# A change to a kernel

A Trainium2 kernel in Tile for eight cores. Each change is traced through the code before it is run; then its result is given, and at the end why.

## The inputs

From the reference program:

~~~python
kernel_name = 'mk_conv_preact_d1_conv_nchw128_fff1d3'
_drawn_inputs = setup_float32
def setup_float32(seed: int = 0):
    np.random.seed(seed)
    _w = jnp.asarray
    def _rec_inputs():
        import jax
        import jax.numpy as jnp
        _gk = jax.random.key(0)
        x = -0.0003972 + 0.9999 * jax.random.normal(jax.random.fold_in(_gk, 1), (64, 128, 64, 25), jnp.float32)
        return x
    x = _rec_inputs()
    def _L0_conv_setup():
        import jax, jax.numpy as jnp
        import numpy as np
        N_HEAD = 8
        key = jax.random.key(0)
        ks = jax.random.split(key, 5)
        N, C, T, V = (64, 128, 64, 25)
        x = jax.random.normal(ks[0], (N, C, T, V), dtype=jnp.float32)
        Wa = jax.random.normal(ks[1], (C, C), dtype=jnp.float32) * (1.0 / np.sqrt(C))
        ba = jax.random.normal(ks[2], (C,), dtype=jnp.float32) * 0.01
        Wp = jax.random.normal(ks[3], (C, C), dtype=jnp.float32) * (1.0 / np.sqrt(C))
        bp = jax.random.normal(ks[4], (C,), dtype=jnp.float32) * 0.01
        temp = jnp.ones((N_HEAD, 1), dtype=jnp.float32)
        denom_bias = jnp.zeros((N_HEAD, 1, 1), dtype=jnp.float32)
        return {'x': x, 'Wa': Wa, 'ba': ba, 'Wp': Wp, 'bp': bp, 'temp': temp, 'denom_bias': denom_bias}
    _L0_conv_all = _L0_conv_setup()
    _L0_conv_in = {k: v for k, v in _L0_conv_all.items() if k in ('Wa', 'ba', 'Wp', 'bp', 'temp', 'denom_bias', )}
    del _L0_conv_all
    return {
        "x": x,
        "L0_conv_Wa": _L0_conv_in["Wa"],
        "L0_conv_ba": _L0_conv_in["ba"],
        "L0_conv_Wp": _L0_conv_in["Wp"],
        "L0_conv_bp": _L0_conv_in["bp"],
        "L0_conv_temp": _L0_conv_in["temp"],
        "L0_conv_denom_bias": _L0_conv_in["denom_bias"],
    }
def setup_float32(seed=0):
    import zlib
    import numpy as np
    out = dict(_drawn_inputs(seed))
    spreads = {'L0_conv_temp': (1.0, 0.6), 'L0_conv_denom_bias': (0.0, 2.0)}
    factors = {'L0_conv_Wa': 25.622, 'L0_conv_ba': 200.0, 'L0_conv_Wp': 25.876, 'L0_conv_bp': 8.0}
    for name, (base, spread) in spreads.items():
        noise = np.random.default_rng([zlib.crc32(name.encode()), seed]).standard_normal(out[name].shape)
        drawn = base * np.exp(spread * noise) if base else spread * noise
        out[name] = jnp.asarray(drawn.astype(out[name].dtype))
    for name, factor in factors.items():
        out[name] = (out[name] * factor).astype(out[name].dtype)
    return out
def setup_inputs():
    return {k: jnp.asarray(v).astype(jnp.bfloat16) for k, v in setup_float32(0).items()}
~~~

## The kernel

This version passes the check below.

~~~python
import numpy as np
import ml_dtypes
from concourse import mybir, bass
from concourse.libnrt import PhysicalAddress, get_dma_mask_from_physical, logical_to_physical_core_id
BF = mybir.dt.bfloat16
F32 = mybir.dt.float32
F16 = mybir.dt.float16
A = mybir.AluOpType
AF = mybir.ActivationFunctionType
AX = mybir.AxisListType.X
EPS_DEN = 1e-8
NB = 13
T = 1600
HALF = [(0, 7), (7, 13)]
LO = [0, 896]
LEN = [896, 704]
RING = 4
P = 9.5
W0, W1, T0, TOT1, C0, C1, SM0, TOT2, D0, D1, O0, X0 = 4, 1.5, 6, 9.5, 10.5, 1.5, 14, 21, 22.5, 1.5, 26, 30
def input_shard_spec():
    return {"x": (("core_a", "core_b", "hbm"), None, None, None)}
def blk_tokens(b):
    return (1472, 1600) if b == 12 else (128 * b, 128 * b + 128)
def const_bf16():
    i = np.arange(128)
    eye = np.eye(128)
    tri = (i[:, None] <= i[None, :]).astype(np.float32)
    late = (i[:, None] >= 64).astype(np.float32)
    head = (i[:, None] // 16 == np.arange(8)[None, :]).astype(np.float32)
    oneh = np.zeros((128, 12, 12))
    for b in range(12):
        oneh[:, b, b] = 1
    cols = [eye, tri, tri * late, np.ones((128, 128)), np.ones((128, 128)) * late, head, oneh.reshape(128, 144)]
    return np.concatenate(cols, axis=1).astype(ml_dtypes.bfloat16)
def const_carry():
    cm = np.zeros((44, T), np.float32)
    t = np.arange(T)
    for k in range(12):
        cm[k] = cm[32 + k] = t >= 128 * (k + 1)
    return cm.astype(ml_dtypes.bfloat16)
def const_select():
    m = np.zeros((NB, 8, NB, 8, 16), np.float32)
    for b in range(NB):
        for h in range(8):
            m[b, h, b, h] = -1.0
    return m.reshape(104, NB * 128).astype(np.float16)
def const_f32():
    i = np.arange(128)
    eye = np.eye(128)
    avg = (i[:, None] // 4 == i[None, :] // 4) * 0.25
    return np.concatenate([eye, avg, np.ones((128, 128))], axis=1).astype(np.float32)
def kernel(tc, ins, outs):
    nc = tc.nc
    ctx = nc.allow_low_precision(reason="bf16 operands of fp32 accumulations")
    with ctx:
        _kernel(tc, nc, ins, outs)
def _kernel(tc, nc, ins, outs):
    V, S, G, PE = nc.vector, nc.scalar, nc.gpsimd, nc.tensor
    xv = ins["x"].rearrange("n c t v -> n c (t v)")
    ov = outs[0].rearrange("n c t v -> n c (t v)")
    cb_d = nc.inline_tensor(const_bf16(), name="cb_d")
    sel_d = nc.inline_tensor(const_select(), name="sel_d")
    cc_d = nc.inline_tensor(const_carry(), name="cc_d")
    cf_d = nc.inline_tensor(const_f32(), name="cf_d")
    with tc.sbuf_pool(name="const", bufs=1) as cp, \
            tc.sbuf_pool(name="land", bufs=1) as lp, \
            tc.sbuf_pool(name="work", bufs=2) as wp, \
            tc.psum_pool(name="big", bufs=3) as bigp, \
            tc.psum_pool(name="sm", bufs=2) as smp:
        S.preload_act_table_set("natural_log_exp_and_others")
        xs = [cp.tile([128, T], BF, name=f"x{s}") for s in range(8)]
        land = [lp.tile([128, 7, T], BF, name=f"land{k}") for k in range(RING)]
        cb = cp.tile([128, 5 * 128 + 152], BF, name="cb")
        cf = cp.tile([128, 384], F32, name="cf")
        cm = cp.tile([44, T], BF, name="cm")
        sel = cp.tile([104, NB, 128], F16, name="sel")
        wa_n = cp.tile([128, 128], BF, name="wa_n")
        wp_n = cp.tile([128, 128], BF, name="wp_n")
        vec = cp.tile([128, 2], BF, name="vec")
        tmpb = cp.tile([128, 8], BF, name="tmpb")
        nc.sync.dma_start(out=xs[0][:], in_=xv[0])
        nc.scalar.dma_start(out=cf[:], in_=cf_d[:])
        nc.scalar.dma_start(out=cb[:], in_=cb_d[:])
        nc.sync.dma_start(out=wa_n[:], in_=ins["L0_conv_Wa"][:, :])
        nc.sync.dma_start(out=wp_n[:], in_=ins["L0_conv_Wp"][:, :])
        nc.sync.dma_start(out=vec[:, 0:1], in_=ins["L0_conv_ba"][:].unsqueeze(1))
        nc.sync.dma_start(out=vec[:, 1:2], in_=ins["L0_conv_bp"][:].unsqueeze(1))
        nc.sync.dma_start(out=tmpb[:], in_=ins["L0_conv_temp"][:, :].rearrange("h o -> o h").to_broadcast([128, 8]))
        nc.scalar.dma_start(out=cm[:], in_=cc_d[:])
        nc.scalar.dma_start(out=sel[:], in_=sel_d[:].rearrange("k (b c) -> k b c", c=128))
        for s in range(1, 8):
            nc.sync.dma_start(out=xs[s][:], in_=xv[s])
        eye, tri, tri12, ones, ones64 = (cb[:, 128 * k:128 * k + 128] for k in range(5))
        oneh = cb[:, 648:792]
        eyef, avgf, onesf = (cf[:, 128 * k:128 * k + 128] for k in range(3))
        waT = cp.tile([128, 128], BF, name="waT")
        wpT = cp.tile([128, 128], BF, name="wpT")
        tb = cp.tile([128, 8], BF, name="tb")
        bias = cp.tile([128, 2], F32, name="bias")
        t0 = smp.tile([128, 1024], BF, name="T", tag="s")
        PE.transpose(t0[:, 0:128], wa_n[:], eye)
        PE.transpose(t0[:, 128:256], wp_n[:], eye)
        V.tensor_copy(out=waT[:], in_=t0[:, 0:128])
        V.tensor_scalar(out=wpT[:], in0=t0[:, 128:256], scalar1=-1.0, scalar2=None, op0=A.mult)
        V.tensor_tensor(out=tb[:], in0=tmpb[:], in1=cb[:, 640:648], op=A.mult)
        V.tensor_copy(out=bias[:, 1:2], in_=vec[:, 1:2])
        s0 = smp.tile([128, 512], F32, name="sm", tag="s")
        PE.matmul(s0[:, 0:1], lhsT=waT[:], rhs=vec[:, 1:2], start=True, stop=True)
        V.tensor_tensor(out=bias[:, 0:1], in0=vec[:, 0:1], in1=s0[:, 0:1], op=A.subtract)
        crs = [cp.tile([44, 128], BF, name=f"cr{k}") for k in range(4)]
        for c in crs:
            V.memset(c[:], 0.0)
        def norm(s):
            st = wp.tile([128, 4, 6], F32, name="st")
            mv = wp.tile([128, 2], F32, name="mv")
            for k in range(4):
                V.bn_stats(out=st[:, k], in_=xs[s][:, 400 * k:400 * k + 400])
            V.bn_aggr(out=mv[:], in_=st[:])
            V.scalar_tensor_tensor(out=mv[:, 1:2], in0=mv[:, 0:1], scalar=mv[:, 0:1], in1=mv[:, 1:2],
                                   op0=A.mult, op1=A.add)
            p = smp.tile([128, 512], F32, name="sm", tag="s")
            PE.matmul(p[:, 0:2], lhsT=avgf, rhs=mv[:], start=True, stop=True)
            g = wp.tile([128, 4], F32, name="g")
            V.tensor_copy(out=g[:, 0:2], in_=p[:, 0:2])
            V.scalar_tensor_tensor(out=g[:, 2:3], in0=g[:, 0:1], scalar=g[:, 0:1], in1=g[:, 1:2],
                                   op0=A.mult, op1=A.subtract)
            S.activation(out=g[:, 3:4], in_=g[:, 2:3], func=AF.Ln, scale=-1.0, bias=epsb[:])
            r = wp.tile([128, 2], F32, name="r")
            S.activation(out=r[:, 0:1], in_=g[:, 3:4], func=AF.Exp, scale=-0.5)
            V.scalar_tensor_tensor(out=r[:, 1:2], in0=g[:, 0:1], scalar=r[:, 0:1], in1=bias[:, 1:2],
                                   op0=A.mult, op1=A.subtract, reverse1=True)
            xn = wp.tile([128, T], BF, name="xn", bufs=4)
            eng = V if s == 0 else G
            eng.tensor_scalar(out=xn[:], in0=xs[s][:], scalar1=r[:, 0:1], scalar2=r[:, 1:2], op0=A.mult, op1=A.add)
            return xn
        epsb = cp.tile([128, 1], F32, name="epsb")
        V.memset(epsb[:], 1e-5)
        tinyb = cp.tile([128, 1], F32, name="tinyb")
        V.memset(tinyb[:], 1e-18)
        def totals(stat, cr):
            p = smp.tile([128, 512], F32, name="tot", tag="s")
            for b in range(12):
                PE.matmul(p[0:12, 0:128], lhsT=oneh[:, 12 * b:12 * b + 12], rhs=stat[:, b], start=b == 0, stop=b == 11)
            V.tensor_copy(out=cr[0:12, :], in_=p[0:12, 0:128])
            V.tensor_tensor(out=cr[32:44, :], in0=p[0:12, 0:128], in1=cr[0:12, :], op=A.subtract)
        def cumsum(stat, cr, h):
            b0, b1 = HALF[h]
            p = bigp.tile([128, 1024], F32, name="big")
            for b in range(b0, b1):
                c0 = 128 * (b - b0)
                w = 64 if b == 12 else 128
                m = tri12[:, 64:128] if b == 12 else tri
                PE.matmul(p[:, c0:c0 + w], lhsT=stat[:, b], rhs=m, start=c0 % 512 == 0, stop=False,
                          skip_group_check=True)
            for c0 in range(0, LEN[h], 512):
                w = min(512, LEN[h] - c0)
                PE.matmul(p[:, c0:c0 + w], lhsT=cr[:], rhs=cm[:, LO[h] + c0:LO[h] + c0 + w],
                          start=False, stop=True, skip_group_check=True)
            return p
        def sample(s):
            xn = norm(s)
            w = wp.tile([128, T], BF, name="w", bufs=4)
            sq = wp.tile([128, T], BF, name="sq", bufs=3)
            sqT = wp.tile([128, NB, 128], BF, name="sqT")
            for h in range(2):
                yield W0 + h * W1
                p = bigp.tile([128, 1024], F32, name="big")
                for c0 in range(0, LEN[h], 512):
                    n = min(512, LEN[h] - c0)
                    PE.matmul(p[:, c0:c0 + n], lhsT=waT[:], rhs=xn[:, LO[h] + c0:LO[h] + c0 + n], start=True, stop=True)
                sl = slice(LO[h], LO[h] + LEN[h])
                S.activation(out=w[:, sl], in_=p[:, 0:LEN[h]], func=AF.Identity, bias=bias[:, 0:1])
                eng = V if s == 0 else G
                eng.tensor_tensor(out=sq[:, sl], in0=w[:, sl], in1=w[:, sl], op=A.mult)
                yield T0 + h * W1
                tp = smp.tile([128, 1024], BF, name="T", tag="s")
                b0, b1 = HALF[h]
                for b in range(b0, b1):
                    a, z = blk_tokens(b)
                    PE.transpose(tp[:, 128 * (b - b0):128 * (b - b0) + 128], sq[:, a:z], eye)
                V.tensor_copy(out=sqT[:, b0:b1], in_=tp[:, 0:128 * (b1 - b0)].rearrange("p (b c) -> p b c", c=128))
            yield TOT1
            totals(sqT, crs[2 * (s % 2)])
            ratio = wp.tile([128, T], BF, name="ratio")
            for h in range(2):
                sl = slice(LO[h], LO[h] + LEN[h])
                yield C0 + h * C1
                p = cumsum(sqT, crs[2 * (s % 2)], h)
                l = wp.tile([128, 896], F32, name="l")
                S.activation(out=l[:, 0:LEN[h]], in_=p[:, 0:LEN[h]], func=AF.Ln, bias=tinyb[:])
                S.activation(out=ratio[:, sl], in_=l[:, 0:LEN[h]], func=AF.Exp, scale=-1.0)
                V.tensor_scalar(out=ratio[:, sl], in0=ratio[:, sl], scalar1=1e12, scalar2=None, op0=A.min)
                V.tensor_tensor(out=ratio[:, sl], in0=ratio[:, sl], in1=sq[:, sl], op=A.mult)
            sq1 = wp.tile([128, NB, 128], BF, name="sq1", bufs=3)
            V.tensor_scalar(out=sq1[:], in0=sqT[:], scalar1=1.0, scalar2=None, op0=A.add)
            yield SM0
            p = smp.tile([128, 512], F32, name="sm", tag="s")
            for b in range(NB):
                a, z = blk_tokens(b)
                PE.matmul(p[:, 8 * b:8 * b + 8], lhsT=ratio[:, a:z], rhs=tb[:], start=True, stop=True)
            tv = p[:, 0:104].rearrange("p (b h) -> p b h", h=8)
            mx = wp.tile([128, 8], F32, name="mx")
            V.tensor_reduce(out=mx[:], in_=p[:, 0:104].rearrange("p (b h) -> p h b", h=8), axis=AX, op=A.max)
            PE.transpose(p[0:8, 224:352], mx[:], eyef)
            m8 = wp.tile([8, 1], F32, name="m8")
            V.tensor_reduce(out=m8[:], in_=p[0:8, 224:352], axis=AX, op=A.max)
            dg = wp.tile([8, 8], F32, name="dg")
            V.tensor_scalar(out=dg[:], in0=eyef[0:8, 0:8], scalar1=m8[:], scalar2=None, op0=A.mult)
            PE.matmul(p[:, 352:360], lhsT=onesf[0:8, :], rhs=dg[:], start=True, stop=True)
            V.tensor_copy(out=mx[:], in_=p[:, 352:360])
            q = wp.tile([128, NB, 8], F32, name="q")
            V.tensor_tensor(out=q[:], in0=tv, in1=mx[:].unsqueeze(1).to_broadcast([128, NB, 8]), op=A.subtract)
            e = wp.tile([128, NB, 8], BF, name="e")
            S.activation(out=e[:], in_=q[:], func=AF.Exp)
            c = p[:, 112:224].rearrange("p (b h) -> p b h", h=8)
            PE.matmul(c[:, 0:12], lhsT=tri, rhs=e[:, 0:12], start=True, stop=False, skip_group_check=True)
            PE.matmul(c[:, 12], lhsT=tri12, rhs=e[:, 12], start=False, stop=False, skip_group_check=True)
            PE.matmul(c[:, 13], lhsT=ones64, rhs=e[:, 12], start=False, stop=False, skip_group_check=True)
            for b in range(12):
                PE.matmul(c[:, b + 1:14], lhsT=ones, rhs=e[:, b].unsqueeze(1).to_broadcast([128, 13 - b, 8]),
                          start=False, stop=b == 11, skip_group_check=True)
            ez = wp.tile([128, 8], F32, name="ez")
            V.tensor_scalar(out=ez[:], in0=c[:, 13], scalar1=EPS_DEN, scalar2=None, op0=A.mult)
            d = wp.tile([128, 14, 8], F32, name="d")
            V.tensor_tensor(out=d[:], in0=c, in1=ez[:].unsqueeze(1).to_broadcast([128, 14, 8]), op=A.add)
            S.activation(out=d[:], in_=d[:], func=AF.Ln)
            V.tensor_tensor(out=q[:], in0=q[:], in1=d[:, 0:13], op=A.add)
            V.tensor_tensor(out=q[:], in0=q[:], in1=d[:, 13:14].to_broadcast([128, NB, 8]), op=A.subtract)
            PE.transpose(p[0:104, 384:512], q[:].rearrange("p b h -> p (b h)"), eyef)
            qT = wp.tile([104, 128], F16, name="qT")
            V.tensor_scalar(out=qT[:], in0=p[0:104, 384:512], scalar1=-1000.0, scalar2=None, op0=A.max)
            pr = wp.tile([128, NB, 128], BF, name="pr")
            G.tensor_tensor(out=pr[:].rearrange("p b (h d) -> p (b h) d", d=16),
                            in0=sq1[:].rearrange("p b (h d) -> p (b h) d", d=16),
                            in1=e[:].rearrange("p b h -> p (b h)").unsqueeze(2).to_broadcast([128, 104, 16]), op=A.mult)
            V.tensor_tensor(out=pr[0:1, 0].rearrange("p (h d) -> p h d", d=16),
                            in0=pr[0:1, 0].rearrange("p (h d) -> p h d", d=16),
                            in1=ez[0:1].unsqueeze(2).to_broadcast([1, 8, 16]), op=A.add)
            yield TOT2
            totals(pr, crs[2 * (s % 2) + 1])
            y = wp.tile([128, T], BF, name="y")
            for h in range(2):
                sl = slice(LO[h], LO[h] + LEN[h])
                yield D0 + h * D1
                p = cumsum(pr, crs[2 * (s % 2) + 1], h)
                S.activation(out=p[:, 0:LEN[h]], in_=p[:, 0:LEN[h]], func=AF.Ln)
                b0, b1 = HALF[h]
                for b in range(b0, b1):
                    c0 = 128 * (b - b0)
                    n = 64 if b == 12 else 128
                    PE.matmul(p[:, c0:c0 + n], lhsT=sel[:, b], rhs=qT[:, 128 - n:128], start=False, stop=True,
                              skip_group_check=True)
                r = wp.tile([128, 896], BF, name="r2")
                S.activation(out=r[:, 0:LEN[h]], in_=p[:, 0:LEN[h]], func=AF.Exp, scale=-1.0)
                V.tensor_tensor(out=y[:, sl], in0=r[:, 0:LEN[h]], in1=w[:, sl], op=A.mult)
            for h in range(2):
                sl = slice(LO[h], LO[h] + LEN[h])
                yield O0 + h * D1
                o = bigp.tile([128, 1024], F32, name="big")
                for c0 in range(0, LEN[h], 512):
                    n = min(512, LEN[h] - c0)
                    a = LO[h] + c0
                    PE.matmul(o[:, c0:c0 + n], lhsT=wpT[:], rhs=y[:, a:a + n], start=True, stop=False)
                    PE.matmul(o[:, c0:c0 + n], lhsT=eye, rhs=xn[:, a:a + n], start=False, stop=True)
                V.scalar_tensor_tensor(out=xs[s][:, sl], in0=o[:, 0:LEN[h]], scalar=0.0, in1=xs[s][:, sl],
                                       op0=A.max, op1=A.add)
        def exchange(cc, s, sem):
            dst_t = land[s % RING]
            for arm in tc.SwitchCoreId([mybir.EngineType.Pool, mybir.EngineType.SP], n=128):
                rank = arm.logical % 8
                base = arm.logical - rank
                phys = [logical_to_physical_core_id(base + r, arm.node_id_4, trn_type="TRN2") for r in range(8)]
                if rank == 0:
                    cc.wait_entry_barrier(synchronizes=[dst_t[:]])
                    nc.sync.dma_start(out=ov[s], in_=xs[s][:])
                    inc = sum(bin(get_dma_mask_from_physical(phys[r], phys[0])).count("1") for r in range(1, 8))
                    cc.wait_inc(sem, inc, acquire=[dst_t[:]])
                    for r in range(1, 8):
                        nc.sync.dma_start(out=ov[8 * r + s], in_=dst_t[:, r - 1])
                else:
                    dst = PhysicalAddress.from_phys(phys[0], node_id=arm.node_id_4)
                    cc.remote_dma(dst_t[:, rank - 1], xs[s][:], remote_sem=sem, pid=dst.pnc, routing_id=dst.rid,
                                  dma_engine_mask=get_dma_mask_from_physical(phys[rank], phys[0]))
        group = [list(range(8))]
        work = [(P * s, s, sample(s)) for s in range(8)]
        def until(time):
            while work and min(w[:2] for w in work) < (time, 0):
                k = min(range(len(work)), key=lambda k: work[k][:2])
                t, s, gen = work[k]
                off = next(gen, None)
                if off is None:
                    del work[k]
                else:
                    work[k] = (P * s + off, s, gen)
        with tc.collective(replica_groups=group, alternate_barrier_sems=True, shared_outs=[t[:] for t in land],
                           sems=RING) as cc:
            for s in range(RING):
                until(P * s + X0)
                exchange(cc, s, cc.sems[s])
        for s in range(RING, 8):
            with tc.collective(replica_groups=group, alternate_barrier_sems=True, shared_outs=[land[s % RING][:]],
                               sems=1) as cc:
                until(P * s + X0)
                exchange(cc, s, cc.sems[0])
~~~

## The check

Each version is built for the chip and then run in the instruction-level simulator with its race detector on. The run must end, and the outputs must be finite and agree with the reference within bounds. A version can fail by a data race, a semaphore race, a deadlock, NaN or inf, wrong values, a read of memory that it has not written, or a refusal by the build. The simulator fills memory that was never written with NaN and refuses most reads of bytes that still belong to an earlier tile. Tile gives a tile its slot at its first write; tiles of one tag take their slots in the order in which the code first writes them, while other ready work may be reordered; a deadlock over slots is found when the kernel is built.

## Change 1, to the kernel above

~~~diff
--- before.py
+++ after.py
@@ -11,12 +11,13 @@
 EPS_DEN = 1e-8
 NB = 13
 T = 1600
-HALF = [(0, 7), (7, 13)]
-LO = [0, 896]
-LEN = [896, 704]
+HALF = [(0, 6), (6, 13)]
+LO = [0, 768]
+LEN = [768, 832]
 RING = 4
 P = 9.5
-W0, W1, T0, TOT1, C0, C1, SM0, TOT2, D0, D1, O0, X0 = 4, 1.5, 6, 9.5, 10.5, 1.5, 14, 21, 22.5, 1.5, 26, 30
+BN, FIN, XN, W0, W1, T0, TOT1, C1, SM0, SM1, SM2, PR, TOT2, D1, Y0, O0, X0 = (
+    0, 0, 1, 4, 1.5, 6, 9.5, 11, 14, 17, 20, 18, 21.5, 23, 25, 26, 30)
 def input_shard_spec():
     return {"x": (("core_a", "core_b", "hbm"), None, None, None)}
 def blk_tokens(b):
@@ -27,10 +28,7 @@
     tri = (i[:, None] <= i[None, :]).astype(np.float32)
     late = (i[:, None] >= 64).astype(np.float32)
     head = (i[:, None] // 16 == np.arange(8)[None, :]).astype(np.float32)
-    oneh = np.zeros((128, 12, 12))
-    for b in range(12):
-        oneh[:, b, b] = 1
-    cols = [eye, tri, tri * late, np.ones((128, 128)), np.ones((128, 128)) * late, head, oneh.reshape(128, 144)]
+    cols = [eye, tri, tri * late, np.ones((128, 128)), np.ones((128, 128)) * late, head]
     return np.concatenate(cols, axis=1).astype(ml_dtypes.bfloat16)
 def const_carry():
     cm = np.zeros((44, T), np.float32)
@@ -39,11 +37,12 @@
         cm[k] = cm[32 + k] = t >= 128 * (k + 1)
     return cm.astype(ml_dtypes.bfloat16)
 def const_select():
-    m = np.zeros((NB, 8, NB, 8, 16), np.float32)
+    m = np.zeros((NB + 1, 8, NB, 8, 16), np.float32)
     for b in range(NB):
         for h in range(8):
             m[b, h, b, h] = -1.0
-    return m.reshape(104, NB * 128).astype(np.float16)
+            m[NB, h, b, h] = 1.0
+    return m.reshape(112, NB * 128).astype(np.float16)
 def const_f32():
     i = np.arange(128)
     eye = np.eye(128)
@@ -70,10 +69,10 @@
         S.preload_act_table_set("natural_log_exp_and_others")
         xs = [cp.tile([128, T], BF, name=f"x{s}") for s in range(8)]
         land = [lp.tile([128, 7, T], BF, name=f"land{k}") for k in range(RING)]
-        cb = cp.tile([128, 5 * 128 + 152], BF, name="cb")
+        cb = cp.tile([128, 5 * 128 + 8], BF, name="cb")
         cf = cp.tile([128, 384], F32, name="cf")
         cm = cp.tile([44, T], BF, name="cm")
-        sel = cp.tile([104, NB, 128], F16, name="sel")
+        sel = cp.tile([112, NB, 128], F16, name="sel")
         wa_n = cp.tile([128, 128], BF, name="wa_n")
         wp_n = cp.tile([128, 128], BF, name="wp_n")
         vec = cp.tile([128, 2], BF, name="vec")
@@ -91,7 +90,6 @@
         for s in range(1, 8):
             nc.sync.dma_start(out=xs[s][:], in_=xv[s])
         eye, tri, tri12, ones, ones64 = (cb[:, 128 * k:128 * k + 128] for k in range(5))
-        oneh = cb[:, 648:792]
         eyef, avgf, onesf = (cf[:, 128 * k:128 * k + 128] for k in range(3))
         waT = cp.tile([128, 128], BF, name="waT")
         wpT = cp.tile([128, 128], BF, name="wpT")
@@ -110,55 +108,80 @@
         crs = [cp.tile([44, 128], BF, name=f"cr{k}") for k in range(4)]
         for c in crs:
             V.memset(c[:], 0.0)
-        def norm(s):
-            st = wp.tile([128, 4, 6], F32, name="st")
-            mv = wp.tile([128, 2], F32, name="mv")
-            for k in range(4):
-                V.bn_stats(out=st[:, k], in_=xs[s][:, 400 * k:400 * k + 400])
-            V.bn_aggr(out=mv[:], in_=st[:])
-            V.scalar_tensor_tensor(out=mv[:, 1:2], in0=mv[:, 0:1], scalar=mv[:, 0:1], in1=mv[:, 1:2],
-                                   op0=A.mult, op1=A.add)
-            p = smp.tile([128, 512], F32, name="sm", tag="s")
-            PE.matmul(p[:, 0:2], lhsT=avgf, rhs=mv[:], start=True, stop=True)
-            g = wp.tile([128, 4], F32, name="g")
-            V.tensor_copy(out=g[:, 0:2], in_=p[:, 0:2])
-            V.scalar_tensor_tensor(out=g[:, 2:3], in0=g[:, 0:1], scalar=g[:, 0:1], in1=g[:, 1:2],
-                                   op0=A.mult, op1=A.subtract)
-            S.activation(out=g[:, 3:4], in_=g[:, 2:3], func=AF.Ln, scale=-1.0, bias=epsb[:])
-            r = wp.tile([128, 2], F32, name="r")
-            S.activation(out=r[:, 0:1], in_=g[:, 3:4], func=AF.Exp, scale=-0.5)
-            V.scalar_tensor_tensor(out=r[:, 1:2], in0=g[:, 0:1], scalar=r[:, 0:1], in1=bias[:, 1:2],
-                                   op0=A.mult, op1=A.subtract, reverse1=True)
-            xn = wp.tile([128, T], BF, name="xn", bufs=4)
-            eng = V if s == 0 else G
-            eng.tensor_scalar(out=xn[:], in0=xs[s][:], scalar1=r[:, 0:1], scalar2=r[:, 1:2], op0=A.mult, op1=A.add)
-            return xn
         epsb = cp.tile([128, 1], F32, name="epsb")
         V.memset(epsb[:], 1e-5)
         tinyb = cp.tile([128, 1], F32, name="tinyb")
         V.memset(tinyb[:], 1e-18)
-        def totals(stat, cr):
-            p = smp.tile([128, 512], F32, name="tot", tag="s")
+        mvs = cp.tile([128, 8, 2], F32, name="mvs")
+        rs = cp.tile([128, 2, 8], F32, name="rs")
+        qs = [cp.tile([128, NB + 1, 8], F32, name=f"q{k}") for k in range(3)]
+        for q in qs:
+            V.memset(q[:, NB], 0.0)
+        def stats(s):
+            st = wp.tile([128, 4, 6], F32, name="st")
+            for k in range(4):
+                V.bn_stats(out=st[:, k], in_=xs[s][:, 400 * k:400 * k + 400])
+            V.bn_aggr(out=mvs[:, s], in_=st[:])
+        def finish_stats(a, z):
+            n = z - a
+            mean, var = mvs[:, a:z, 0], mvs[:, a:z, 1]
+            m2 = wp.tile([128, 6], F32, name="m2")
+            V.tensor_tensor(out=m2[:, 0:n], in0=mean, in1=mean, op=A.mult)
+            V.tensor_tensor(out=var, in0=var, in1=m2[:, 0:n], op=A.add)
+            p = smp.tile([128, 512], F32, name="avg", tag="s")
+            PE.matmul(p[:, 0:2 * n], lhsT=avgf, rhs=mvs[:, a:z].rearrange("p s k -> p (s k)"), start=True, stop=True)
+            g = wp.tile([128, 6, 2], F32, name="g")
+            V.tensor_copy(out=g[:, 0:n].rearrange("p s k -> p (s k)"), in_=p[:, 0:2 * n])
+            V.tensor_tensor(out=m2[:, 0:n], in0=g[:, 0:n, 0], in1=g[:, 0:n, 0], op=A.mult)
+            V.tensor_tensor(out=m2[:, 0:n], in0=g[:, 0:n, 1], in1=m2[:, 0:n], op=A.subtract)
+            S.activation(out=m2[:, 0:n], in_=m2[:, 0:n], func=AF.Ln, bias=epsb[:])
+            S.activation(out=rs[:, 0, a:z], in_=m2[:, 0:n], func=AF.Exp, scale=-0.5)
+            V.tensor_tensor(out=m2[:, 0:n], in0=g[:, 0:n, 0], in1=rs[:, 0, a:z], op=A.mult)
+            V.tensor_scalar(out=rs[:, 1, a:z], in0=m2[:, 0:n], scalar1=-1.0, scalar2=bias[:, 1:2],
+                            op0=A.mult, op1=A.add)
+        def block_sums(stat, cr, p):
             for b in range(12):
-                PE.matmul(p[0:12, 0:128], lhsT=oneh[:, 12 * b:12 * b + 12], rhs=stat[:, b], start=b == 0, stop=b == 11)
-            V.tensor_copy(out=cr[0:12, :], in_=p[0:12, 0:128])
-            V.tensor_tensor(out=cr[32:44, :], in0=p[0:12, 0:128], in1=cr[0:12, :], op=A.subtract)
-        def cumsum(stat, cr, h):
-            b0, b1 = HALF[h]
+                if b < 6:
+                    PE.matmul(p[:, 128 * b:128 * b + 128], lhsT=stat[:, b], rhs=tri, start=b % 4 == 0, stop=False,
+                              skip_group_check=True)
+            for b in range(12):
+                PE.matmul(p[:, 1008 + b:1009 + b], lhsT=stat[:, b], rhs=ones[:, 0:1], start=False, stop=False,
+                          skip_group_check=True)
+            tot = wp.tile([128, 12], F32, name="tot")
+            V.tensor_copy(out=tot[:], in_=p[:, 1008:1020])
+            sp = p[0:12, 768:896]
+            PE.matmul(sp, lhsT=tot[:], rhs=eyef, start=False, stop=False, is_transpose=True, skip_group_check=True)
+            V.tensor_copy(out=cr[0:12, :], in_=sp)
+            V.tensor_tensor(out=cr[32:44, :], in0=sp, in1=cr[0:12, :], op=A.subtract)
+        def second_half(stat):
             p = bigp.tile([128, 1024], F32, name="big")
-            for b in range(b0, b1):
-                c0 = 128 * (b - b0)
+            for b in range(6, NB):
+                c0 = 128 * (b - 6)
                 w = 64 if b == 12 else 128
                 m = tri12[:, 64:128] if b == 12 else tri
                 PE.matmul(p[:, c0:c0 + w], lhsT=stat[:, b], rhs=m, start=c0 % 512 == 0, stop=False,
                           skip_group_check=True)
+            return p
+        def carry(p, cr, h):
             for c0 in range(0, LEN[h], 512):
                 w = min(512, LEN[h] - c0)
                 PE.matmul(p[:, c0:c0 + w], lhsT=cr[:], rhs=cm[:, LO[h] + c0:LO[h] + c0 + w],
                           start=False, stop=True, skip_group_check=True)
-            return p
+        SL = [slice(LO[h], LO[h] + LEN[h]) for h in range(2)]
         def sample(s):
-            xn = norm(s)
+            stats(s)
+            yield FIN if s < 2 else 6 - P
+            if s == 0:
+                finish_stats(0, 1)
+            elif s == 1:
+                finish_stats(1, 2)
+            elif s == 2:
+                finish_stats(2, 8)
+            yield XN
+            xn = wp.tile([128, T], BF, name="xn", bufs=4)
+            eng = V if s == 0 else G
+            eng.tensor_scalar(out=xn[:], in0=xs[s][:], scalar1=rs[:, 0, s:s + 1], scalar2=rs[:, 1, s:s + 1],
+                              op0=A.mult, op1=A.add)
             w = wp.tile([128, T], BF, name="w", bufs=4)
             sq = wp.tile([128, T], BF, name="sq", bufs=3)
             sqT = wp.tile([128, NB, 128], BF, name="sqT")
@@ -168,10 +191,9 @@
                 for c0 in range(0, LEN[h], 512):
                     n = min(512, LEN[h] - c0)
                     PE.matmul(p[:, c0:c0 + n], lhsT=waT[:], rhs=xn[:, LO[h] + c0:LO[h] + c0 + n], start=True, stop=True)
-                sl = slice(LO[h], LO[h] + LEN[h])
-                S.activation(out=w[:, sl], in_=p[:, 0:LEN[h]], func=AF.Identity, bias=bias[:, 0:1])
+                S.activation(out=w[:, SL[h]], in_=p[:, 0:LEN[h]], func=AF.Identity, bias=bias[:, 0:1])
                 eng = V if s == 0 else G
-                eng.tensor_tensor(out=sq[:, sl], in0=w[:, sl], in1=w[:, sl], op=A.mult)
+                eng.tensor_tensor(out=sq[:, SL[h]], in0=w[:, SL[h]], in1=w[:, SL[h]], op=A.mult)
                 yield T0 + h * W1
                 tp = smp.tile([128, 1024], BF, name="T", tag="s")
                 b0, b1 = HALF[h]
@@ -180,39 +202,45 @@
                     PE.transpose(tp[:, 128 * (b - b0):128 * (b - b0) + 128], sq[:, a:z], eye)
                 V.tensor_copy(out=sqT[:, b0:b1], in_=tp[:, 0:128 * (b1 - b0)].rearrange("p (b c) -> p b c", c=128))
             yield TOT1
-            totals(sqT, crs[2 * (s % 2)])
+            cr = crs[2 * (s % 2)]
+            p = bigp.tile([128, 1024], F32, name="big")
+            block_sums(sqT, cr, p)
             ratio = wp.tile([128, T], BF, name="ratio")
             for h in range(2):
-                sl = slice(LO[h], LO[h] + LEN[h])
-                yield C0 + h * C1
-                p = cumsum(sqT, crs[2 * (s % 2)], h)
-                l = wp.tile([128, 896], F32, name="l")
+                if h == 1:
+                    yield C1
+                    p = second_half(sqT)
+                carry(p, cr, h)
+                l = wp.tile([128, 832], F32, name="l")
                 S.activation(out=l[:, 0:LEN[h]], in_=p[:, 0:LEN[h]], func=AF.Ln, bias=tinyb[:])
-                S.activation(out=ratio[:, sl], in_=l[:, 0:LEN[h]], func=AF.Exp, scale=-1.0)
-                V.tensor_scalar(out=ratio[:, sl], in0=ratio[:, sl], scalar1=1e12, scalar2=None, op0=A.min)
-                V.tensor_tensor(out=ratio[:, sl], in0=ratio[:, sl], in1=sq[:, sl], op=A.mult)
+                S.activation(out=ratio[:, SL[h]], in_=l[:, 0:LEN[h]], func=AF.Exp, scale=-1.0)
+                V.tensor_scalar(out=ratio[:, SL[h]], in0=ratio[:, SL[h]], scalar1=1e12, scalar2=None, op0=A.min)
+                V.tensor_tensor(out=ratio[:, SL[h]], in0=ratio[:, SL[h]], in1=sq[:, SL[h]], op=A.mult)
             sq1 = wp.tile([128, NB, 128], BF, name="sq1", bufs=3)
             V.tensor_scalar(out=sq1[:], in0=sqT[:], scalar1=1.0, scalar2=None, op0=A.add)
             yield SM0
             p = smp.tile([128, 512], F32, name="sm", tag="s")
             for b in range(NB):
                 a, z = blk_tokens(b)
-                PE.matmul(p[:, 8 * b:8 * b + 8], lhsT=ratio[:, a:z], rhs=tb[:], start=True, stop=True)
-            tv = p[:, 0:104].rearrange("p (b h) -> p b h", h=8)
+                PE.matmul(p[:, 8 * b:8 * b + 8], lhsT=ratio[:, a:z], rhs=tb[:], start=b == 0, stop=False,
+                          skip_group_check=True)
             mx = wp.tile([128, 8], F32, name="mx")
             V.tensor_reduce(out=mx[:], in_=p[:, 0:104].rearrange("p (b h) -> p h b", h=8), axis=AX, op=A.max)
-            PE.transpose(p[0:8, 224:352], mx[:], eyef)
+            PE.matmul(p[0:8, 256:384], lhsT=mx[:], rhs=eyef, start=False, stop=False, is_transpose=True,
+                      skip_group_check=True)
             m8 = wp.tile([8, 1], F32, name="m8")
-            V.tensor_reduce(out=m8[:], in_=p[0:8, 224:352], axis=AX, op=A.max)
+            V.tensor_reduce(out=m8[:], in_=p[0:8, 256:384], axis=AX, op=A.max)
             dg = wp.tile([8, 8], F32, name="dg")
-            V.tensor_scalar(out=dg[:], in0=eyef[0:8, 0:8], scalar1=m8[:], scalar2=None, op0=A.mult)
-            PE.matmul(p[:, 352:360], lhsT=onesf[0:8, :], rhs=dg[:], start=True, stop=True)
-            V.tensor_copy(out=mx[:], in_=p[:, 352:360])
-            q = wp.tile([128, NB, 8], F32, name="q")
-            V.tensor_tensor(out=q[:], in0=tv, in1=mx[:].unsqueeze(1).to_broadcast([128, NB, 8]), op=A.subtract)
+            V.tensor_scalar(out=dg[:], in0=eyef[0:8, 0:8], scalar1=m8[:], scalar2=-1.0, op0=A.mult, op1=A.mult)
+            PE.matmul(p[:, 0:104].rearrange("p (b h) -> p b h", h=8), lhsT=onesf[0:8, :],
+                      rhs=dg[:].unsqueeze(1).to_broadcast([8, NB, 8]), start=False, stop=True, skip_group_check=True)
+            q = qs[s % 3]
             e = wp.tile([128, NB, 8], BF, name="e")
-            S.activation(out=e[:], in_=q[:], func=AF.Exp)
-            c = p[:, 112:224].rearrange("p (b h) -> p b h", h=8)
+            S.activation(out=e[:].rearrange("p b h -> p (b h)"), in_=p[:, 0:104], func=AF.Exp)
+            V.tensor_copy(out=q[:, 0:NB].rearrange("p b h -> p (b h)"), in_=p[:, 0:104])
+            yield SM1
+            p = smp.tile([128, 512], F32, name="C", tag="s")
+            c = p[:, 0:112].rearrange("p (b h) -> p b h", h=8)
             PE.matmul(c[:, 0:12], lhsT=tri, rhs=e[:, 0:12], start=True, stop=False, skip_group_check=True)
             PE.matmul(c[:, 12], lhsT=tri12, rhs=e[:, 12], start=False, stop=False, skip_group_check=True)
             PE.matmul(c[:, 13], lhsT=ones64, rhs=e[:, 12], start=False, stop=False, skip_group_check=True)
@@ -224,25 +252,31 @@
             d = wp.tile([128, 14, 8], F32, name="d")
             V.tensor_tensor(out=d[:], in0=c, in1=ez[:].unsqueeze(1).to_broadcast([128, 14, 8]), op=A.add)
             S.activation(out=d[:], in_=d[:], func=AF.Ln)
-            V.tensor_tensor(out=q[:], in0=q[:], in1=d[:, 0:13], op=A.add)
-            V.tensor_tensor(out=q[:], in0=q[:], in1=d[:, 13:14].to_broadcast([128, NB, 8]), op=A.subtract)
-            PE.transpose(p[0:104, 384:512], q[:].rearrange("p b h -> p (b h)"), eyef)
-            qT = wp.tile([104, 128], F16, name="qT")
-            V.tensor_scalar(out=qT[:], in0=p[0:104, 384:512], scalar1=-1000.0, scalar2=None, op0=A.max)
+            yield PR
             pr = wp.tile([128, NB, 128], BF, name="pr")
             G.tensor_tensor(out=pr[:].rearrange("p b (h d) -> p (b h) d", d=16),
                             in0=sq1[:].rearrange("p b (h d) -> p (b h) d", d=16),
                             in1=e[:].rearrange("p b h -> p (b h)").unsqueeze(2).to_broadcast([128, 104, 16]), op=A.mult)
-            V.tensor_tensor(out=pr[0:1, 0].rearrange("p (h d) -> p h d", d=16),
+            G.tensor_tensor(out=pr[0:1, 0].rearrange("p (h d) -> p h d", d=16),
                             in0=pr[0:1, 0].rearrange("p (h d) -> p h d", d=16),
                             in1=ez[0:1].unsqueeze(2).to_broadcast([1, 8, 16]), op=A.add)
+            yield SM2
+            V.tensor_tensor(out=q[:], in0=q[:], in1=d[:], op=A.add)
+            p = smp.tile([128, 512], F32, name="qt", tag="s")
+            PE.transpose(p[0:112, 0:128], q[:].rearrange("p b h -> p (b h)"), eyef)
+            qT = wp.tile([112, 128], F16, name="qT")
+            V.tensor_scalar(out=qT[:], in0=p[0:112, 0:128], scalar1=-1000.0, scalar2=None, op0=A.max)
+            V.memset(q[:, NB], 0.0)
             yield TOT2
-            totals(pr, crs[2 * (s % 2) + 1])
+            cr = crs[2 * (s % 2) + 1]
+            p = bigp.tile([128, 1024], F32, name="big")
+            block_sums(pr, cr, p)
             y = wp.tile([128, T], BF, name="y")
             for h in range(2):
-                sl = slice(LO[h], LO[h] + LEN[h])
-                yield D0 + h * D1
-                p = cumsum(pr, crs[2 * (s % 2) + 1], h)
+                if h == 1:
+                    yield D1
+                    p = second_half(pr)
+                carry(p, cr, h)
                 S.activation(out=p[:, 0:LEN[h]], in_=p[:, 0:LEN[h]], func=AF.Ln)
                 b0, b1 = HALF[h]
                 for b in range(b0, b1):
@@ -250,19 +284,18 @@
                     n = 64 if b == 12 else 128
                     PE.matmul(p[:, c0:c0 + n], lhsT=sel[:, b], rhs=qT[:, 128 - n:128], start=False, stop=True,
                               skip_group_check=True)
-                r = wp.tile([128, 896], BF, name="r2")
+                r = wp.tile([128, 832], BF, name="r2")
                 S.activation(out=r[:, 0:LEN[h]], in_=p[:, 0:LEN[h]], func=AF.Exp, scale=-1.0)
-                V.tensor_tensor(out=y[:, sl], in0=r[:, 0:LEN[h]], in1=w[:, sl], op=A.mult)
+                V.tensor_tensor(out=y[:, SL[h]], in0=r[:, 0:LEN[h]], in1=w[:, SL[h]], op=A.mult)
             for h in range(2):
-                sl = slice(LO[h], LO[h] + LEN[h])
-                yield O0 + h * D1
+                yield O0 + h * W1
                 o = bigp.tile([128, 1024], F32, name="big")
                 for c0 in range(0, LEN[h], 512):
                     n = min(512, LEN[h] - c0)
                     a = LO[h] + c0
                     PE.matmul(o[:, c0:c0 + n], lhsT=wpT[:], rhs=y[:, a:a + n], start=True, stop=False)
                     PE.matmul(o[:, c0:c0 + n], lhsT=eye, rhs=xn[:, a:a + n], start=False, stop=True)
-                V.scalar_tensor_tensor(out=xs[s][:, sl], in0=o[:, 0:LEN[h]], scalar=0.0, in1=xs[s][:, sl],
+                V.scalar_tensor_tensor(out=xs[s][:, SL[h]], in0=o[:, 0:LEN[h]], scalar=0.0, in1=xs[s][:, SL[h]],
                                        op0=A.max, op1=A.add)
         def exchange(cc, s, sem):
             dst_t = land[s % RING]
@@ -282,7 +315,7 @@
                     cc.remote_dma(dst_t[:, rank - 1], xs[s][:], remote_sem=sem, pid=dst.pnc, routing_id=dst.rid,
                                   dma_engine_mask=get_dma_mask_from_physical(phys[rank], phys[0]))
         group = [list(range(8))]
-        work = [(P * s, s, sample(s)) for s in range(8)]
+        work = [(min(P * s, 3 * s), s, sample(s)) for s in range(8)]
         def until(time):
             while work and min(w[:2] for w in work) < (time, 0):
                 k = min(range(len(work)), key=lambda k: work[k][:2])
~~~

### Trace

1. The diff, in order.
   - Constants: the halves become 768 and 832 columns; there is a new schedule tuple with `FIN`, `XN`, `SM1`, `SM2`, `PR`.
   - `const_bf16` drops `oneh`, so `cb` is 648 wide. `const_select` and `sel` grow to 112 rows.
   - `norm` is split into `stats(s)` and `finish_stats(a, z)` over shared tiles `mvs` [128,8,2] and `rs` [128,2,8]. Three `qs` tiles have column block 13 zeroed.
   - `totals`/`cumsum` become `block_sums`, `second_half` and `carry`; column sums and a transpose use spare columns of a "big" tile.
   - `sample` gets new yields. The softmax matmuls share one bank and one start. The `C` and `qt` tiles use tag "s". The row-0 `pr` fix moves to Pool.
   - `work` starts each sample at `min(P * s, 3 * s)`.

2. PSUM space. "big" holds 3 tiles of 1024 fp32, two banks each, so 6 banks. Tag "s" holds 2 of one bank. That is 8 banks in all, the limit, and unchanged. The transpose tile takes 7*128 = 896 of 1024 bf16 in half 1, which fits.

3. `block_sums`, first half. Do the bits survive?
   - b=0 starts bank 0 (cols 0-511) and b=4 starts bank 1 (512-1023). b=5 writes 640-767, where the bits are clear, so it overwrites.
   - The sums at 1008..1019 carry `start=False` in bank 1 and are issued after b=4, so they also overwrite.
   - The fp32 transpose to `p[0:12, 768:896]` touches columns with clear bits. The Trainium skill's PSUM page gives the bit-clearing behaviour to transposes of 1- or 2-byte elements, while an fp32 transpose set its bits, so columns 512-767 keep theirs.
   - `carry(p, cr, 0)` then adds over 0-511 and 512-767 only. The layout holds.

4. `second_half`: b=6 gives c0=0 and starts bank 0; b=10 gives c0=512 and starts bank 1; b=12 gives c0=768, w=64, ending at 832 = `LEN[1]`. Token 768+768 = 1536 matches the late half of block 12 (1472..1600). The sizes agree.

5. Softmax bank. b=0 starts, and b=1..12 overwrite clear columns 8b. The maximum transposes into 256..383 of quadrant 0, also clear. The K=8 matmul adds `-m8[h]` to 0..103, because `dg` carries the factor -1.0. `e` and `q` then read the shifted logits. Nothing is double-counted.

6. `q` and `sel`. Is the subtraction of the log total lost? `q[:, 13]` is 0 plus `d[:, 13]`, and rows 104..111 of `sel` hold +1, so the added term is -(q_b + d_b) + d13, as before. After the transpose, `V.memset(q[:, NB], 0.0)` restores the zero; `qs[s % 3]` returns at 28.5+14 against 20, after its last use. The meaning is kept.

7. Pool row fix: `pr` and `ez` are both in SBUF, so the operands are legal for Pool. The preceding Pool writer and the `ez` producer are tile accesses whose dependencies are tracked. `d`, `e` and `ez` last at most 4 schedule units against a spacing of 9.5 with two slots.

8. `mvs`: who writes each column before `finish_stats` reads it? The generator runs `stats(s)` on its first `next`, keyed by `min(P * s, 3 * s)`: s=0 at 0, s=1 at 3, s=2 at 6, s=3 at 9, s=4 at 12, s=5 at 15, s=6 at 18, s=7 at 21.
   - The next stop is `yield FIN if s < 2 else 6 - P`, re-keyed as `P * s + off`: s=0 at 0, s=1 at 9.5, s=2 at 19 + 6 - 9.5 = 15.5.
   - At s=2 the code calls `finish_stats(2, 8)`, which reads `mvs[:, 2:8, 0]` and `mvs[:, 2:8, 1]`.

9. Does `until` run s=6 and s=7 earlier anyway? It takes `min(range(len(work)), key=lambda k: work[k][:2])`, the smallest (time, s), on each trip. The first call is `until(30)`. Around the point in question the order is stats(5) at (15, 5), then `finish_stats(2, 8)` at (15.5, 2), with s=6 still waiting at (18, 6) and s=7 at (21, 7). Nothing pulls those two forward. Entries of samples 0 and 1 interleave but do not advance generators 6 and 7.

10. Could another line write `mvs[:, 6:8]` first, or could the scheduler move stats(6) ahead?
   - `mvs` has no memset; its only writers are `V.bn_aggr(out=mvs[:, s], ...)` and the in-place `var` update inside `finish_stats`.
   - Tile builds dependencies from the order in which the code issues accesses, so a later `bn_aggr` to the same bytes is held behind the earlier read as a write-after-read.
   - The first instruction, `V.tensor_tensor(out=m2[:, 0:n], in0=mean, in1=mean, ...)` with n=6, therefore reads two columns that were never written.

11. Consequence. Were the read let through, columns 6 and 7 would be NaN. The averaging matmul takes them as separate output columns, so `rs[:, :, 6:8]` would be NaN and samples 6 and 7 with it. The later `bn_aggr` for 6 and 7 fills `mvs`, but no second `finish_stats` follows. The fault is the same on all eight cores.

12. Remaining place: the exchange and the collectives keep their lines, and `X0` is still 30. `xs[6]` and `xs[7]` are loaded by DMA before any of this. No new semaphore use appears.

13. Weighing. The PSUM bit handling, the `sel` rework and the slots hold. The ordering of `finish_stats(2, 8)` at 15.5 against stats at 18 and 21 is certain on every schedule, and it is met early as a read of `mvs` bytes without a writer. The forecast is a refused read of unwritten memory, with NaN as the way the same fault could show if the read itself is not flagged.

Verdict before the run: it reads memory that it has not written, or goes out of bounds (chance of passing: 4 in 100).

### Result

The version read memory that it had not written, or went out of bounds.

~~~text
concourse.bass_interp.WorkerFailure: Worker process crashed during simulation: 1 (exit code 1), 2 (exit code 1), 3 (exit code 1), 4 (exit code 1), 5 (exit code 1), 6 (exit code 1), 7 (exit code 1), 8 (exit code 1)
Worker 1 raised RuntimeError: Attempt to read data for sbuf tensor mvs_173 (id: 36) accessed memory that's partially uninitialized
(The other workers' errors are in this exception's `raised`, and on stderr.)
~~~

## Trying a fix

Steps 8 to 10 found this fault. The message's `mvs_173` (id: 36) is the tile `mvs`, partially uninitialized because `finish_stats(2, 8)` at 15.5 precedes `stats(6)` at 18 and `stats(7)` at 21. A step of `2 * s` puts them at 12 and 14.

~~~diff
--- before.py
+++ after.py
@@ -316,5 +316,5 @@
                                   dma_engine_mask=get_dma_mask_from_physical(phys[rank], phys[0]))
         group = [list(range(8))]
-        work = [(min(P * s, 3 * s), s, sample(s)) for s in range(8)]
+        work = [(min(P * s, 2 * s), s, sample(s)) for s in range(8)]
         def until(time):
             while work and min(w[:2] for w in work) < (time, 0):
~~~

With starts at 0, 2, up to 14, all six columns 2 to 7 have a `bn_aggr` before the read at 15.5, and sample 2 still reads `rs` only at 20. Later keys stay as they were, and `st` is used up within each `stats` call, so no slot is held longer. What remains is a fault hidden by the early stop, most likely in the `start=False` transposes or in the `fp16` rounding of the two terms in `qT`; both look sound on paper. Chance of passing: 85 in 100.

The patched version passed the check.

The run confirms the reordered keys: the refused read is gone, and no second fault showed in the check; the patched version was not run on a chip. The patch cures the fault with one factor and keeps the batched `finish_stats(2, 8)` and everything else the change set out to do. It gives up only the later starts of `stats(1)` to `stats(7)`. The order still rests on hand-set keys, with 14 against 15.5.

## Why change 1 failed

The rule that decides the case is that memory must be written before its first read; it comes from the check's text. Before the change, `norm(s)` filled its own `mv` and read it in one step of the generator, so no queue key could come between the two.

A chip would compute wrong values (not run): `rs` for samples 6 and 7 would be computed from whatever `mvs` held, and nothing calls `finish_stats` for them again.

The trace in hindsight. The forecast before the first run was right. Steps 8 to 10 decided it: the keys, the smallest-key rule of `until`, and the absence of any earlier writer of `mvs[:, 6:8]`. The result settles step 13's doubt about how the fault would show: the simulator refuses the read itself, so the NaN of step 11 was not reached. The PSUM and softmax findings of steps 3 to 6 concern lines that the patched version keeps, and its pass agrees with them.

To carry over. Where a change batches per-item work into one call inside a hand-timed generator queue, compute the key at which each item's producer runs and compare it with the key of the batched read, for the last items as well as the first.
